# A change to a kernel

A Trainium2 kernel in Tile. Each change is traced through the code before it is run; then its result is given, and at the end why.

## The inputs

From the reference program:

~~~python
kernel_name = 'mk_gnn_resnorm_d1_gnn_r8_91c47e'
~~~

The reference program's inputs, by name, type and shape:

~~~text
x: float32 [6250, 128]
src: int32 [106250]
dst: int32 [106250]
edge_attr_64: float32 [106250, 64]
edge_weight: float32 [106250]
node_vec: float32 [6250]
L0_gnn_time_w: float32 [32]
L0_gnn_time_b: float32 [32]
L0_gnn_Wq1: float32 [128, 128]
L0_gnn_bq1: float32 [128]
L0_gnn_Wk1: float32 [128, 128]
L0_gnn_bk1: float32 [128]
L0_gnn_Wv1: float32 [128, 128]
L0_gnn_bv1: float32 [128]
L0_gnn_We1: float32 [96, 128]
L0_gnn_Ws1: float32 [128, 128]
L0_gnn_bs1: float32 [128]
L0_gnn_Wq2: float32 [128, 128]
L0_gnn_bq2: float32 [128]
L0_gnn_Wk2: float32 [128, 128]
L0_gnn_bk2: float32 [128]
L0_gnn_Wv2: float32 [128, 128]
L0_gnn_bv2: float32 [128]
L0_gnn_We2: float32 [96, 128]
L0_gnn_Ws2: float32 [128, 128]
L0_gnn_bs2: float32 [128]
L0_gnn_bn_g: float32 [128]
L0_gnn_bn_b: float32 [128]
~~~

## The kernel

This version passes the check below. Parts that the changes do not touch are left out, as marked.

~~~python
from contextlib import ExitStack
import concourse.bass as bass
import concourse.tile as tile
from concourse import mybir
from concourse._compat import with_exitstack
F32 = mybir.dt.float32
I32 = mybir.dt.int32
AF = mybir.ActivationFunctionType
OP = mybir.AluOpType
AX = mybir.AxisListType
P = 128
D = 128
H = 2
C = D // H
MSG = 64
TD = 32
ED = TD + MSG
GT = 4
GE = GT * P
LOG_GE = 9
RW = MSG + 3
# ... lines 22 to 34 left out
T = 8
CE = T * P
NN = P // H
NQ = 4
GN = NN // NQ
GH = P // NQ
QE = CE // NQ
NC = 104
NG = NQ * NC
EW = ED + 1
BITS = 8
PAD = 1 << 13
EC = ED + 2 * BITS
FW = 1 + D + EC
APART = 2.0 ** 120
# ... lines 50 to 55 stand in the diff
            time_w, time_b, conv1, conv2, bn_g, bn_b, out):
    nc = tc.nc
    N = x.shape[0]
    E = src.shape[0]
    NB = -(-N // P)
    NP = NB * P
    NF = N // P
    NR = N - NF * P
    EP = next(p for p in range(P, 0, -1) if E % p == 0)
    EC = E // EP
    G = E // GE + NB
    const = ctx.enter_context(tc.tile_pool(name="const", bufs=1))
    dram = ctx.enter_context(tc.tile_pool(name="dram", bufs=1, space=bass.MemoryType.DRAM))
# ... lines 69 to 80 left out
    before = const.tile([P, P], F32, name="before")
    nc.vector.tensor_scalar(before, jp, 0.0, None, op0=OP.is_gt)
# ... lines 83 to 87 left out
    nc.vector.tensor_scalar(row1, row, 1.0, None, op0=OP.add)
    def bcast(name, ap, n):
        t = const.tile([P, n], F32, name=name)
        nc.sync.dma_start(t, bass.AP(tensor=ap.tensor, offset=ap.offset, ap=[[0, P], [1, n]]))
# ... lines 92 to 96 left out
    order = ctx.enter_context(ExitStack())
    op = order.enter_context(tc.tile_pool(name="order", bufs=1))
# ... lines 99 to 115 left out
    for c, w in ((1, conv1), (2, conv2)):
# ... lines 117 to 120 left out
        for i, m in enumerate("kvs"):
            nc.sync.dma_start(wkvs[:, i, :], w["W" + m])
            b = w["b" + m]
            nc.sync.dma_start(bkvs[:, i, :], bass.AP(tensor=b.tensor, offset=b.offset, ap=[[0, P], [1, D]]))
# ... lines 125 to 128 left out
        nc.vector.tensor_scalar(bqs, bq, 1.0 / C ** 0.5, None, op0=OP.mult)
        wt[c] = (wq, bqs, wkvs, bkvs, we)
    tw = bcast("tw", time_w, TD)
    tb = bcast("tb", time_b, TD)
# ... lines 133 to 136 left out
    step = RW * GT * (-(-64 // GT))
    zeros = op.tile([P, step], F32, name="zeros")
    nc.gpsimd.memset(zeros, 0.0)
    for s in range(0, span, step):
        n = min(step, span - s)
# ... lines 142 to 149 left out
    nc.vector.tensor_scalar(lo1, lo_i, 1.0, None, op0=OP.add)
    srcf = op.tile([EP, EC], F32, name="srcf")
    nc.vector.tensor_copy(srcf, srci)
    with tc.tile_pool(name="ow", bufs=2) as ow, tc.tile_pool(name="ops", bufs=1, space=bass.MemoryType.PSUM) as ops:
        per = op.tile([EP, NB], F32, name="per")
        for b in range(NB):
            oh = ow.tile([EP, EC], F32, name="oh")
            nc.vector.tensor_scalar(oh, hi, float(b), None, op0=OP.is_equal, op1=OP.add, accum_out=per[:, b:b + 1])
# ... lines 158 to 162 left out
        nc.vector.tensor_scalar(ng_i, tot, float(GE - 1), None, op0=OP.add)
# ... lines 164 to 168 left out
        nc.vector.tensor_tensor_scan(sgi, ones[:, :NB], ng, 0.0, OP.mult, OP.add)
# ... lines 170 to 172 left out
        nc.vector.scalar_tensor_tensor(off, sg[:EP], float(GE), pre, op0=OP.mult, op1=OP.add)
# ... lines 174 to 177 left out
        for b in range(NB):
            nc.vector.scalar_tensor_tensor(blk, gi, sg[:, b:b + 1], blk, op0=OP.is_ge, op1=OP.add)
        rows = const.tile([P, G], I32, name="rows")
        nc.vector.tensor_scalar(rows, blk, float(P), row, op0=OP.mult, op1=OP.add)
        same = const.tile([P, G], F32, name="same")
# ... lines 183 to 185 left out
        nc.vector.tensor_scalar(fresh, same, 1.0, -LOWEST, op0=OP.subtract, op1=OP.mult)
        posf = op.tile([EP, EC], F32, name="posf")
        nc.vector.memset(posf, -1.0)
        for b in range(NB):
# ... lines 190 to 192 left out
            nc.vector.tensor_tensor_scan(run, ones[:EP, 0:1].to_broadcast([EP, EC]), oh, off[:, b:b + 1],
                                         OP.mult, OP.add)
# ... lines 195 to 200 left out
    def project(c, b0, n, hT, kv_d, qt_d, work, psum):
# ... lines 202 to 206 left out
        nc.scalar.activation(qs[:, :n].rearrange("p b n -> p (b n)"), pq[:, :n * P], AF.Identity, bias=bqs,
                             scale=1.0 / C ** 0.5)
# ... lines 209 to 218 left out
    with tc.tile_pool(name="pw", bufs=2) as pw, tc.tile_pool(name="pps", bufs=2, space=bass.MemoryType.PSUM) as pps:
        for b0 in range(0, NB, 4):
            n = min(4, NB - b0)
            pt = pps.tile([P, GE], F32, name="pt")
# ... lines 223 to 229 left out
    with tc.tile_pool(name="rw", bufs=3) as rwp:
# ... lines 231 to 267 left out
    def conv(c, kv_d, qt_d, agg_d):
        we = wt[c][4]
        w = 2 * D + (c == 1)
        with ExitStack() as cs:
            load = cs.enter_context(tc.tile_pool(name=f"load{c}", bufs=3))
            work = cs.enter_context(tc.tile_pool(name=f"work{c}", bufs=3))
# ... lines 274 to 276 left out
            p_pt = cs.enter_context(tc.tile_pool(name=f"p_pt{c}", bufs=2, space=bass.MemoryType.PSUM))
# ... lines 278 to 325 left out
            def back(g, qt, kve, kt, mask):
# ... lines 327 to 348 left out
                for h in range(H):
                    nc.scalar.activation(s[:, h, :], s[:, h, :], AF.Exp, bias=neg[:, h:h + 1],
                                         accum_out=sums[:, h:h + 1])
                    pp = p_pt.tile([P, GT, P], F32, name="pp")
                    for t in range(GT):
                        nc.tensor.transpose(pp[:, t, :], s[:, h, t * P:(t + 1) * P], ident)
                    pt = work.tile([P, GT, P], F32, name="pt")
# ... lines 356 to 370 left out
                res = work.tile([P, D], F32, name="res")
# ... lines 372 to 380 left out
    with ExitStack() as bs:
        one = bs.enter_context(tc.tile_pool(name="bn1", bufs=1))
        pw = bs.enter_context(tc.tile_pool(name="bnw", bufs=2))
        pps = bs.enter_context(tc.tile_pool(name="bnp", bufs=2, space=bass.MemoryType.PSUM))
        hT = one.tile([P, NP], F32, name="hT")
        for b0 in range(0, NB, 4):
# ... lines 387 to 390 left out
            pt = pps.tile([P, GE], F32, name="pt")
# ... lines 392 to 404 left out
        scale = one.tile([P, 1], F32, name="scale")
# ... lines 406 to 413 left out
    with tc.tile_pool(name="ln", bufs=2) as ln:
        nb = 7
        for b0 in range(0, NB, nb):
# ... lines 417 to 422 left out
            mean = ln.tile([P, nb], F32, name="mean")[:, :n]
# ... lines 424 to 441 left out
def load_features(nc, pl, x, node_vec):
    N = x.shape[0]
    NF = N // P
    NR = N - NF * P
    rows = pl.rows = pl.hT[:, :NF * (1 + D)].rearrange("p (b d) -> p b d", d=1 + D)
    pl.cuts = list(zip(range(0, NF, 12), [*range(12, NF, 12), NF]))
# ... lines 448 to 453 left out
def pass_features(nc, pl, dram, N):
    NF = pl.rows.shape[1]
    pl.xv_d = dram.tile([N, 1 + D], F32, name="xv_d")
    to = pl.xv_d[:NF * P, :].rearrange("(p b) d -> p b d", b=NF)
# ... lines 458 to 463 left out
def room(nc, pl, const, c, w, brief=None):
    wq, wk = ((brief or const).tile([P, D], F32, name=f"{name}{c}") for name in ("fwq", "fwk"))
    web, ws = (const.tile([P, D], F32, name=f"{name}{c}") for name in ("fwe", "fws"))
    bq, bk = (const.tile([P, 1], F32, name=f"{name}{c}") for name in ("fbq", "fbk"))
    nc.gpsimd.memset(web[:32], 0.0)
    pl.raw[c] = (wq, wk, web, bq, bk)
    pl.web[c] = web
    pl.ws[c] = ws
# ... lines 472 to 480 left out
    nc.sync.dma_start(t, bass.AP(tensor=ap.tensor, offset=ap.offset, ap=[[0, P], [1, n]]))
    return t
def load_others(nc, pl, const, conv2, bn_g, bn_b):
    for i, (to, ap) in enumerate(pl.later):
# ... lines 485 to 487 left out
    pl.bs2 = broadcast(nc, const, "fbs2", conv2["bs"], D)
    yield
    pl.bng = load_column(nc.sync, const, "fbng", bn_g)
    pl.bnb = load_column(nc.sync, const, "fbnb", bn_b)
    yield
def matrices(nc, pl, c, const, bank, brief=None):
    wq, wk, web, bq, bk = pl.raw[c]
    turned = []
    for i, w in enumerate((wq, wk, web)):
        pt = bank()
        nc.tensor.transpose(pt, w, pl.ident)
        t = (brief or const).tile([P, P], F32, name=f"ftr{c}{i}")
        if i < 2:
            nc.scalar.copy(t, pt)
        else:
            nc.vector.memset(t, 0.0)
            nc.vector.tensor_copy(t[:, :ED], pt[:, P - EW:P - 1])
            nc.vector.tensor_copy(t[:, ED:EW], bk)
        turned.append(t)
        yield
    wqt, wkt, wett = turned
    for i, kt in enumerate((wkt, wett)):
        for h in range(H):
            r = slice(h * C, (h + 1) * C)
            pm = bank()
            nc.tensor.matmul(pm, wqt[r, :], kt[r, :], start=True, stop=True)
            a = const.tile([P, P], F32, name=f"fm{c}{h}{i}")
            nc.scalar.activation(a, pm, AF.Copy, scale=-1.0 / C ** 0.5)
            pb = bank()
            nc.tensor.matmul(pb[:, 0:1], kt[r, :], bq[r, :], start=True, stop=True)
            b = const.tile([P, 1], F32, name=f"fb{c}{h}{i}")
            nc.vector.tensor_scalar(b, pb[:, 0:1], -1.0 / C ** 0.5, None, op0=OP.mult)
            pl.mats[c].append((a, b))
            yield
    if c == 0:
        pl.mats[c].append((pl.ws[0], pl.bs1))
def codes(nc, pl, const, mw, bank):
# ... lines 525 to 528 left out
    nc.vector.tensor_scalar(cn[:, ED:ED + BITS], bits, 0.0, APART, op0=OP.not_equal, op1=OP.mult)
    nc.vector.tensor_scalar(cn[:, ED + BITS:EC], bits, 0.0, APART, op0=OP.is_equal, op1=OP.mult)
    pt = bank()
    nc.tensor.transpose(pt, cn, pl.ident)
    pl.code = const.tile([P, P], F32, name="fcode")
    nc.vector.tensor_copy(pl.code, pt)
def tables(nc, pl, c, fT, b0, work, bank):
    o = work.tile([P, GE, H, 2], F32, name="fo", tag="fo", bufs=1)
    for i, (a, b) in enumerate(pl.mats[c]):
        pg = bank()
        pl.step = nc.tensor.matmul(pg, a, fT, start=True, stop=True)
        if i == 2 * H:
            skip = work.tile([P, GE], F32, name="fskip", tag="fskip", bufs=1)
            nc.scalar.activation(skip, pg, AF.Identity, bias=b)
            nc.scalar.dma_start(pl.skip_d[:, b0 * GE:(b0 + 1) * GE], skip)
        elif i < H:
            nc.scalar.activation(o[:, :, i, 0], pg, AF.Identity, bias=b)
        else:
            nc.vector.scalar_tensor_tensor(
                o[:, :, i - H, 1].rearrange("p (b n) -> p b n", n=P), pg.rearrange("p (b n) -> p b n", n=P), b,
                pl.code[:, None, :].to_broadcast([P, GE // P, P]), op0=OP.add, op1=OP.add)
        if i == 2 * H - 1:
            nc.scalar.dma_start(pl.tab_d[c][:, b0 * GE:(b0 + 1) * GE], o)
        yield
def turn_features(nc, pl, mp, N):
    xT = pl.xT
    NF = pl.rows.shape[1]
    nc.vector.memset(xT[:, N:], 0.0)
    lanes = xT[:, :NF * P].rearrange("d (p b) -> d b p", b=NF)
    for b0 in range(0, NF, 4):
        n = min(4, NF - b0)
        px = mp.tile([P, 4, P], F32, name="fpx")
        for i in range(n):
            nc.tensor.transpose(px[:, i], pl.rows[:, b0 + i, 1:], pl.ident)
        eng = nc.scalar.copy if b0 // 4 % 2 else nc.vector.tensor_copy
        eng(lanes[:, b0:b0 + n], px[:, :n])
    if N > NF * P:
        px = mp.tile([P, 4, P], F32, name="fpx")
        nc.tensor.transpose(px[:, 0], pl.rest[:, 1:], pl.ident)
        nc.vector.tensor_copy(xT[:, NF * P:N], px[:, 0, :N - NF * P])
@with_exitstack
def ordered(ctx: ExitStack, tc: tile.TileContext, pl, x, dst, edge_attr_64, conv2, bn_g, bn_b, out):
    nc = tc.nc
    N = x.shape[0]
# ... lines 573 to 575 left out
    ident, wv, web, tw, tb = pl.ident, pl.wv, pl.web, pl.tw, pl.tb
    const = ctx.enter_context(tc.tile_pool(name="fconst", bufs=1))
    dram = ctx.enter_context(tc.tile_pool(name="fdram", bufs=1, space=bass.MemoryType.DRAM))
    h_d = dram.tile([N + NN, D], F32, name="h_d")
    hn_d = dram.tile([N, D], F32, name="hn_d")
    at_round = [0]
    stats = const.tile([P, -(-N // GE), 6], F32, name="fstats")
    res_d = dram.tile([NP, D], F32, name="res_d")
    enc_d = dram.tile([NC, P, T * TD], F32, name="enc_d")
    et_d = dram.tile([NC, EC, CE], F32, name="et_d")
    xT = pl.xT = const.tile([P, NP], F32, name="fxT")
    def bounds(j):
        return max(0, N - GN * (NG - j)), min(N - GN if j % NQ else N - NN, GN * j)
# ... lines 589 to 597 left out
    def targets():
# ... lines 599 to 601 left out
        for i in range(1, NQ):
            nc.vector.tensor_scalar(lane[:, 2:3], lane[:, 0:1], GH * i - 0.5, -float(GH), op0=OP.is_gt, op1=OP.mult)
# ... lines 604 to 611 left out
        pg = pl.bank().rearrange("p (i c) -> p i c", c=P)
# ... lines 613 to 616 left out
        nc.vector.tensor_scalar(none, pg[:, 1, :NC], float(H), own, op0=OP.mult, op1=OP.is_le)
        nc.vector.tensor_scalar(target, pg[:, 0, :NC], float(H), own, op0=OP.mult, op1=OP.add)
        nc.vector.scalar_tensor_tensor(target, none, float(P), target, op0=OP.mult, op1=OP.add)
    AHEAD = 4
    SINGLE, LATE = 43, 85
    def encoded(j):
        return j - 3 if SINGLE <= j < LATE else j - 2
    RAW = 6
    hidden = list(range(-(-N // GE)))
    def conv(c, extra, first_blocks=None):
        cs = ExitStack()
        load = cs.enter_context(tc.tile_pool(name=f"fload{c}", bufs=6 if c else AHEAD + 3))
        work = cs.enter_context(tc.tile_pool(name=f"fwork{c}", bufs=2))
        small = cs.enter_context(tc.tile_pool(name=f"fsmall{c}", bufs=3))
# ... lines 631 to 638 stand in the diff
        outgoing = []
        def send(n=1):
            for _ in range(min(n, len(outgoing))):
                to, rows = outgoing.pop(0)
                nc.sync.dma_start(to, rows)
        groups = [slice(g * GH, (g + 1) * GH) for g in range(NQ)]
        norm = [None, None, None]
        done = []
        def fetch(k):
            s = ch[k] = Plan()
            s.behind = ch.get(k - 1)
            if c:
                send()
            s.nb = []
            for j in range(NQ * k, NQ * k + NQ):
# ... lines 654 to 660 stand in the diff
            else:
                e0 = k * CE + whole * P
                nc.vector.memset(f[:, whole:], 0.0)
                nc.sync.dma_start(f[:, :whole, attr], edge_attr_64[k * CE:e0, :].rearrange("(t p) d -> p t d", p=P))
                nc.sync.dma_start(f[:E - e0, whole, attr], edge_attr_64[e0:, :])
            if c:
                nc.vector.memset(f[:, :, D + EW:1 + D + EW], 1.0)
            else:
                bits = small.tile([P, T, BITS], I32, name="fbits")
                nc.vector.tensor_tensor(bits, pl.dsts[:, :, k:k + 1].to_broadcast([P, T, BITS]),
                                        pl.bitm[:, None, :].to_broadcast([P, T, BITS]), OP.bitwise_and)
                nc.vector.tensor_scalar(f[:, :, D + EW:D + EW + BITS], bits, 0.0, None, op0=OP.is_equal)
                nc.vector.tensor_scalar(f[:, :, D + EW + BITS:], bits, float(NN), None, op0=OP.min)
            s.tab = load.tile([P, NN * H, 2], F32, name="ftab")
            for g, r in enumerate(groups):
                nc.sync.dma_start(s.tab[:, r], pl.tab_d[c][:, bass.ds(s.nb[g], GN)].rearrange("p n h w -> p (n h) w"))
            if c == 0:
                s.skip = load.tile([P, NN], F32, name="fsk", bufs=AHEAD + 4)
                nc.sync.dma_start(s.skip, pl.skip_d[:, bass.ds(s.nb[0], NN)])
            if c:
                s.z = load.tile([P, T, TD], F32, name="fz", bufs=AHEAD)
# ... lines 682 to 688 stand in the diff
            f = ch[k].f
            for t in rows:
                if k == NC - 1 and t > whole:
                    continue
                row = nc.gpsimd.indirect_dma_start(
                    out=f[:, t, (1 if c else 0):1 + D], out_offset=None, in_=(h_d[:N, :] if k < RAW else hn_d) if c else pl.xv_d,
                    in_offset=bass.IndirectOffsetOnAxis(ap=pl.srcs[:, t, k:k + 1], axis=0))
                if behind is not None:
                    tc.add_manual_dep(row.ins, behind.ins.name, together, reason="the row gathers of a chunk keep TensorE's pace")
                    behind = None
        shape = [P, T, TD]
        def lead(k):
            return 3 if c else AHEAD
        def yield_first(bring):
            if not c:
                bring(range(T))
                return
            bring(range(5))
            bring(range(5, T), pl.step)
            first_blocks()
        def hide(n):
            step = None
            for b0 in hidden[:n]:
                step = put_rows(hn_d, b0, *turned_rows(b0, small.tile([P, GE // P, P], F32, name="fhn", bufs=4)))
            del hidden[:n]
            return step
        args, turned = [], []
        def encode(k):
            s = ch[k]
            if not args:
                args.append(work.tile([P, 2, T, TD], F32, name="farg"))
            arg = args[0][:, len(args) - 1]
            args.append(k)
            rel = work.tile([P, T], F32, name="frel")
# ... lines 723 to 726 left out
            nc.vector.tensor_scalar(turn, arg, INV_2PI, 0.25, op0=OP.mult, op1=OP.add)
            nc.vector.tensor_scalar(turn, turn, ROUND, ROUND, op0=OP.add, op1=OP.subtract)
            for part in (PI_A, PI_B, PI_C):
                nc.vector.scalar_tensor_tensor(arg, turn, -part, arg, op0=OP.mult, op1=OP.add)
            nc.vector.tensor_scalar(arg, arg, -3 * HALF_PI, HALF_PI, op0=OP.max, op1=OP.min)
        def sine():
            arg, *of = args
            args.clear()
            z = work.tile([P, 2, T, TD], F32, name="fzs")
            nc.scalar.activation(z[:, :len(of)], arg[:, :len(of)], AF.Sin, bias=qpi)
            turned.extend((k, z[:, i]) for i, k in enumerate(of))
        def place():
            for k, z in turned:
                nc.vector.tensor_copy(ch[k].f[:, :, 1 + D:1 + D + TD], z)
                nc.sync.dma_start(enc_d[k].rearrange("p (t d) -> p t d", d=TD), z)
            turned.clear()
        def turn_in(k, u):
            s = ch[k]
            if u == 0:
                s.ft = work.tile([P, CE], F32, name="fft")
                if c == 0:
                    s.et = work.tile([EC, CE], F32, name="fet")
# ... lines 749 to 758 stand in the diff
            for t in range(4):
                last = nc.tensor.transpose(pe[:EC, t * P:(t + 1) * P], s.f[:, u * 4 + t, 1 + D:], ident)
            nc.scalar.copy(s.et[:, u * GE:(u + 1) * GE], pe[:EC])
            if u:
                nc.sync.dma_start(et_d[k], s.et)
            return last
        def score(k):
            s = ch[k]
            n = len(window(k, 0)) * P
            s.ps = p_s.tile([P, GE], F32, name="fps")[:, :n]
            todo = []
            for g, r in enumerate(groups):
                tiles, at = window(k, g), 0
                for own in (False, True):
                    part = [t for t in tiles if (t >= 0) == own]
                    for i in range(2 if part else 0):
                        todo.append((at, g, r, s if own else s.behind, i, tiles.index(part[0]) * P, part[0] % T * P, len(part) * P))
                        at += len(part) * P
            steps = []
            for _, _, r, of, i, to, at, n in sorted(todo, key=lambda one: one[:2]):
                kd = EC if i else D
                steps.append(nc.tensor.matmul(s.ps[r, to:to + n], s.tab[:kd, r, i], (of.et if i else of.ft)[:kd, at:at + n],
                                              start=i == 0, stop=i == 1))
            half, step = steps[NQ - 1], steps[-1]
            return half, step
        def lowest(k):
            s = ch[k]
            low = small.tile([P, 1], F32, name="flow")
            nc.vector.tensor_reduce(low, s.ps, AX.X, OP.min)
            s.bias = small.tile([P, 1], F32, name="fm")
            nc.vector.tensor_scalar(s.bias, low, HIGHEST, None, op0=OP.min)
        def weigh(k):
            s = ch[k]
            s.s = work.tile([P, GE], F32, name="fs")
            nc.scalar.activation(s.s[:, :s.ps.shape[1]], s.ps, AF.Exp, bias=s.bias, scale=-1.0)
        def turn_weights(k):
            s = ch[k]
            s.pt = work.tile([P, GE], F32, name="fpt")
            n = len(window(k, 0))
# ... lines 798 to 810 stand in the diff
            for t in range(n):
                for g, r in enumerate(groups):
                    i = tiles[g][t]
                    f = (s if i >= 0 else s.behind).f
                    steps.append(nc.tensor.matmul(s.pa[r], s.pt[:, t * P + g * GH:t * P + (g + 1) * GH],
                                                  f[:, i % T, 1:1 + D + EW], start=t == 0, stop=t == n - 1))
            return steps[3], steps[7], steps[-1]
        def divide(k):
            s = ch[k]
            inv = small.tile([P, 1], F32, name="finv")
            nc.vector.tensor_scalar(inv, s.pa[:, D + ED:], 1e-30, None, op0=OP.max)
            nc.vector.reciprocal(inv, inv)
            s.a = small.tile([P, D + EW], F32, name="fa", bufs=2)
            nc.vector.tensor_scalar(s.a, s.pa, inv, None, op0=OP.mult)
            s.sel = small.tile([P, P], F32, name="fsel", bufs=2)
            nc.vector.tensor_scalar(s.sel, place_of, target[:, k:k + 1], None, op0=OP.is_equal)
        def normalise(k):
            rows = ch[k].f[:, :, 1:1 + D]
            for i, op in enumerate((OP.mult, OP.add)):
                nc.vector.tensor_tensor(rows, rows, pl.spread[:, None, i].to_broadcast([P, T, D]), op)
            nc.vector.tensor_scalar(rows, rows, 0.0, None, op0=OP.max)
        def finish_turn(k):
# ... lines 833 to 861 stand in the diff
                if k == NC - 1:
                    send(len(outgoing))
                    nc.sync.dma_start(hT[:, N - NN:N], res)
                else:
                    outgoing.append((hT[:, bass.ds(s.nb[0], NN)], res))
                    send()
                if k == NC - 1:
                    pr = pl.bank()[:NN, :P]
                    nc.tensor.transpose(pr, res, ident)
                    rows = small.tile([NN, P], F32, name="fhl", bufs=1)
                    nc.vector.tensor_copy(rows, pr)
                    nc.sync.dma_start(h_d[N - NN:N, :], rows)
                return
            k0 = max(i for i in STARTS if i <= k)
            g = k - k0
            n = next(i for i in (*STARTS, NC) if i > k) - k0
            if g == 0:
                norm[:] = [lnp.tile([NN, LG, D], F32, name="fy"), lnp.tile([NN, LG], F32, name="fvar"), []]
            y, var, where = norm
# ... lines 881 to 887 stand in the diff
            nc.scalar.activation(sq, y[:, g], AF.Square, accum_out=var[:, g:g + 1])
            if g == n - 1:
                nc.vector.tensor_scalar(var[:, :n], var[:, :n], 1.0 / D, EPS, op0=OP.mult, op1=OP.add)
                nc.scalar.activation(var[:, :n], var[:, :n], AF.Sqrt)
                if k < NC - 2:
                    spare = small.tile([1, 1], F32, name="fspare", bufs=2)
                    nc.scalar.activation(spare, pl.ones[0:1, 0:1], AF.Exp)
                nc.vector.reciprocal(var[:, :n], var[:, :n])
                for i, at_ in enumerate(where):
                    done.append((k0 + i, at_, y[:, i], var[:, i:i + 1]))
        def store(j, at, rows, scale):
            o = small.tile([NN, D], F32, name="fout", bufs=6)
            nc.scalar.activation(o, rows, AF.Copy, scale=scale)
            if j == NC - 1:
                outgoing.append((out[N - NN:N, :], o))
                return
            outgoing.append((out[bass.ds(at, NN), :], o))
# ... lines 905 to 915 stand in the diff
                    for j in coming:
                        gather(j, rows, behind)
                for j in coming:
                    fetch(j)
                if not c:
                    send()
                elif not coming:
                    send(2)
                if k == -lead(-NC):
                    yield_first(bring)
                elif k < -1 and c:
                    for t in range(0, T, 2):
                        bring((t, t + 1), hide(1) if t else None)
                elif k < -1:
                    bring(range(T))
                elif not filling:
                    bring(range(1), ended)
# ... lines 933 to 939 stand in the diff
                    bring((2,), step)
                place()
                if on(k - 2):
                    divide(k - 2)
                if c == 0 and k == NC + 1:
                    at_round[0] = k
# ... lines 946 to 952 stand in the diff
                if on(k - 2):
                    step = finish_turn(k - 2)
                if k >= -1 and not filling:
                    bring((3,), step)
                step = turn_in(k + 1, 0) if on(k + 1) else None
                if k >= -1:
                    bring(range(5) if filling else (4,), step)
                if on(k):
                    weigh(k)
                step = turn_in(k + 1, 1) if on(k + 1) else None
                if k >= -1:
                    bring((5,), step)
                if not c:
                    send()
                for j in (k + 2, k + 3):
                    if c == 0 and on(j) and encoded(j) == k:
                        encode(j)
                        if not SINGLE <= j < LATE:
                            sine()
                if k >= 0:
                    at_round[0] = k
                    if c and hidden:
                        hide(4 if k == 0 else 3)
                    else:
# ... lines 977 to 990 stand in the diff
                if k >= -1:
                    for t, step in zip((6, 7), steps):
# ... lines 993 to 1000 stand in the diff
                    send(len(outgoing))
                score(last - 1)
                turn_weights(last - 2)
                divide(last - 3)
                lowest(last - 1)
                weigh(last - 1)
                finish_turn(last - 3)
                turn_in(last, 0)
                attributes(last - 1)
                finish(last - 3)
                put()
                gather_sums(last - 2)
                turn_weights(last - 1)
                divide(last - 2)
                finish_turn(last - 2)
                attributes(last)
                gather_sums(last - 1)
                finish(last - 2)
                put()
                turn_in(last, 1)
                score(last)
                divide(last - 1)
                finish_turn(last - 1)
                lowest(last)
                weigh(last)
                turn_weights(last)
                finish(last - 1)
                put()
                gather_sums(last)
                divide(last)
                finish_turn(last)
                finish(last)
            at_round[0] = 2 * NC
            for _ in extra:
                pass
            for rows in done:
                store(*rows)
            send(len(outgoing))
    NT = NP // GE
    with tc.tile_pool(name="fpw", bufs=2) as pw:
        with tc.tile_pool(name="ftp", bufs=3, space=bass.MemoryType.PSUM) as mp, tc.manual_schedule():
# ... lines 1042 to 1050 left out
        def turned_rows(b0, rows=None):
            r0 = b0 * GE
            n = -(-min(GE, N - r0) // P)
            pt = pl.bank().rearrange("p (b d) -> p b d", d=P)
            for i in range(n):
                step = nc.tensor.transpose(pt[:, i], hT[:, r0 + i * P:r0 + (i + 1) * P], ident)
            if rows is None:
                rows = pw.tile([P, GE // P, P], F32, name="fhr", bufs=2)
            nc.vector.tensor_copy(rows[:, :n], pt[:, :n])
            return rows, step
        def put_rows(to, b0, rows, step):
# ... lines 1062 to 1064 left out
            if full:
                nc.sync.dma_start(to[r0:r0 + full * P, :].rearrange("(b p) d -> p b d", p=P), rows[:, :full])
            left = n - full * P
            for a, b in ((0, left // 16 * 16), (left // 16 * 16, left)):
                if a < b:
                    nc.sync.dma_start(to[r0 + full * P + a:r0 + full * P + b, :], rows[a:b, full])
            return step
        def rest():
            def second():
                yield from load_others(nc, pl, const, conv2, bn_g, bn_b)
                yield from matrices(nc, pl, 1, const, lambda: pl.bank()[:, :P])
# ... lines 1076 to 1078 left out
            for b0 in range(1, NT):
                yield from tables(nc, pl, 0, xT[:, b0 * GE:(b0 + 1) * GE], b0, pw, lambda: pl.bank())
# ... lines 1081 to 1086 left out
            for b0, k in enumerate(needs):
                while at_round[0] < 3 + k:
# ... lines 1089 to 1094 left out
            while at_round[0] < 2 * NC:
# ... lines 1096 to 1103 left out
        nc.vector.tensor_scalar(std, moments[:, 1:], EPS, None, op0=OP.add)
        nc.scalar.activation(std, std, AF.Sqrt)
        scale = pl.scale = const.tile([P, 1], F32, name="fscale")
        nc.vector.reciprocal(scale, std)
        nc.vector.tensor_mul(scale, scale, pl.bng)
        shift = pl.shift = const.tile([P, 1], F32, name="fshift")
        nc.vector.tensor_mul(shift, scale, moments[:, 0:1])
        nc.vector.tensor_sub(shift, pl.bnb, shift)
        def residual(b0):
# ... lines 1113 to 1122 left out
            pg = pl.bank().rearrange("p (b d) -> p b d", d=D)
# ... lines 1124 to 1128 left out
        def block(b0):
            res = residual(b0)
            next(res)
            yield from tables(nc, pl, 1, hT[:, b0 * GE:(b0 + 1) * GE], b0, pw, lambda: pl.bank())
            next(res, None)
            yield
        def relu(b0):
            r = slice(b0 * GE, (b0 + 1) * GE)
            nc.scalar.activation(hT[:, r], hT[:, r], AF.Relu, bias=shift, scale=scale)
# ... lines 1138 to 1140 left out
        with tc.tile_pool(name="fpp2", bufs=3, space=bass.MemoryType.PSUM) as pp, tc.manual_schedule():
            pl.bank = lambda: pp.tile([P, GE], F32, name="fpg")
# ... lines 1143 to 1159 left out
def tile_gnn_resnorm(ctx: ExitStack, tc: tile.TileContext, x, src, dst, edge_attr_64, edge_weight, node_vec,
                     time_w, time_b, conv1, conv2, bn_g, bn_b, out):
    nc = tc.nc
    N = x.shape[0]
    E = src.shape[0]
    keep = ctx.enter_context(tc.tile_pool(name="keep", bufs=1))
# ... lines 1166 to 1169 left out
    with tc.tile_pool(name="plan", bufs=1) as pl, tc.tile_pool(name="planw", bufs=2) as mw, \
            tc.tile_pool(name="planp", bufs=2, space=bass.MemoryType.PSUM) as pp, tc.manual_schedule():
# ... lines 1172 to 1178 left out
        got.raw, got.web, got.ws, got.mats = {}, {}, {}, ([], [])
# ... lines 1180 to 1187 left out
        def rows(eng, to, flat, n, parts=((0, 96), (96, NC - 1)), end=None):
# ... lines 1189 to 1197 left out
        for i, at in enumerate((-3 * P - 1, P)):
# ... lines 1199 to 1201 left out
        for to, ap in room(nc, got, keep, 0, conv1, pl):
            nc.scalar.dma_start(to, ap)
        got.bs1 = load_column(nc.scalar, keep, "fbs1", conv1["bs"])
        got.wv = [keep.tile([P, D], F32, name=f"fwv{c}") for c in (0, 1)]
# ... lines 1206 to 1223 left out
        def bank():
            return pp.tile([P, P], F32, name="fpt")
        def wide():
            return pp.tile([P, GE], F32, name="fpx")
# ... lines 1228 to 1230 left out
        def columns(t, to):
# ... lines 1232 to 1235 left out
            for t0 in range(0, T, 4):
                pt = pp.tile([P, 4, NC], F32, name="fpx")
# ... lines 1238 to 1247 left out
        px = pp.tile([1, NQ, P], F32, name="ppick", bufs=1)
        py = pp.tile([1, NQ, P], F32, name="ppick2", bufs=1)
# ... lines 1250 to 1260 left out
        at = starts.rearrange("a c i -> a (c i)")
# ... lines 1262 to 1271 left out
        nc.vector.scalar_tensor_tensor(most[:, :first], ahead[:, :first], 0.0, nbf[:, :first], op0=OP.add, op1=OP.is_ge,
                                       accum_out=edge[:, 0:1])
# ... lines 1274 to 1279 left out
        nc.vector.scalar_tensor_tensor(most[:, 0:NQ], ends[:, 0], 0.0, nbf[:, first:NG], op0=OP.add, op1=OP.is_ge,
                                       accum_out=edge[:, 3:4])
        nc.vector.scalar_tensor_tensor(most[:, 0:NQ - 1], ends[:, 1, :NQ - 1], 0.0, nbf[:, first + 1:NG], op0=OP.add,
                                       op1=OP.is_lt, accum_out=edge[:, 4:5])
        for i, (of, limit, op) in enumerate(((nbf[:, first - 1:first], N - NN - GN - 0.5, OP.is_lt),
                                             (nbf[:, first - NQ:first - NQ + 1], N - NN + 0.5, OP.is_gt),
                                             (nbf[:, first - 1:first], N - GN + 0.5, OP.is_gt),
                                             (at[:, first:first + 1], N - NN - 0.5, OP.is_lt))):
# ... lines 1288 to 1310 left out
        pt = wide()
# ... lines 1312 to 1329 left out
def launch_program(arrays):
# ... lines 1331 to 1334 left out
    for name, a in arrays.items():
        a = np.ascontiguousarray(a)
        given[f"in_{name}"] = a
        args[name] = nc.dram_tensor(f"in_{name}", a.shape, mybir.dt.from_np(a.dtype), kind="ExternalInput").ap()
# ... lines 1339 to 1349 left out
~~~

## The check

Each version is built for the chip and then run in the instruction-level simulator with its race detector on. The run must end, and the outputs must be finite and agree with the reference within bounds. A version can fail by a data race, a semaphore race, a deadlock, NaN or inf, wrong values, a read of memory that it has not written, or a refusal by the build. The simulator fills memory that was never written with NaN and refuses most reads of bytes that still belong to an earlier tile. Tile gives a tile its slot at its first write; tiles of one tag take their slots in the order in which the code first writes them, while other ready work may be reordered; a deadlock over slots is found when the kernel is built.

## Change 1, to the kernel above

~~~diff
--- before.py
+++ after.py
@@ -50,6 +50,7 @@
 HIGHEST = 2.0 ** 119
 LG = 2
 SWITCH = NC - 3
+STEADY = NC - 8
 STARTS = (*range(0, NC - 2, LG), NC - 2, NC - 1)
 @with_exitstack
 def general(ctx: ExitStack, tc: tile.TileContext, x, src, dst, edge_attr_64, edge_weight, node_vec,
@@ -631,8 +632,14 @@
         lnp = cs.enter_context(tc.tile_pool(name="fln", bufs=2)) if c else None
         p_tr = cs.enter_context(tc.tile_pool(name=f"fp_tr{c}", bufs=4, space=bass.MemoryType.PSUM))
         p_s = cs.enter_context(tc.tile_pool(name=f"fp_s{c}", bufs=2, space=bass.MemoryType.PSUM))
-        p_a = cs.enter_context(tc.tile_pool(name=f"fp_a{c}", bufs=2, space=bass.MemoryType.PSUM))
+        p_a = cs.enter_context(tc.tile_pool(name=f"fp_a{c}", bufs=1 if c else 2, space=bass.MemoryType.PSUM))
+        p_o = cs.enter_context(tc.tile_pool(name="fp_o", bufs=1, space=bass.MemoryType.PSUM)) if c else None
         pl.bank = lambda: p_tr.tile([P, GE], F32, name="fpg", tag="tr")
+        joined = p_o.tile([P, 4, P], F32, name="fpo") if c else None
+        waiting = []
+        def then(step):
+            step() if not pl.later_copies else waiting.append(step)
+        pl.later_copies = False
         together = mybir.DependencyInfo(mybir.DependencyClass.Sync, mybir.DependencyReason.DATA)
         ets = [pl.xT[:EC, i * CE:(i + 1) * CE] for i in range(AHEAD + 2)]
         ch = {}
@@ -654,7 +661,7 @@
                 lo, hi = bounds(j)
                 s.nb.append(lo if lo == hi else N - GN * (NG - j) if j >= NG - NQ else
                             nc.sync.value_load(pl.nbs[0:1, j:j + 1], min_val=lo, max_val=hi))
-            s.f = f = load.tile([P, T, FW], F32, name="ff")
+            s.f = f = load.tile([P, T, FW], F32, name="ff", bufs=AHEAD + 3)
             attr = slice(1 + D + TD, D + EW)
             if k < NC - 1:
                 nc.sync.dma_start(f[:, :, attr], edge_attr_64[k * CE:(k + 1) * CE, :].rearrange("(t p) d -> p t d", p=P))
@@ -682,7 +689,7 @@
                 nc.sync.dma_start(s.z, enc_d[k].rearrange("p (t d) -> p t d", d=TD))
                 s.et = ets[k % len(ets)]
                 nc.sync.dma_start(s.et, et_d[k])
-                s.r = load.tile([NN, D], F32, name="fr", bufs=7)
+                s.r = load.tile([NN, D], F32, name="fr", bufs=9)
                 nc.sync.dma_start(s.r, res_d[bass.ds(s.nb[0], NN), :])
                 send()
         def gather(k, rows, behind=None):
@@ -749,10 +756,11 @@
             px = p_tr.tile([P, GE], F32, name="fpx", tag="tr")
             for t in range(4):
                 last = nc.tensor.transpose(px[:, t * P:(t + 1) * P], s.f[:, u * 4 + t, 1:1 + D], ident)
+            to = s.ft[:, u * GE:(u + 1) * GE]
             if c and k < RAW:
-                nc.scalar.activation(s.ft[:, u * GE:(u + 1) * GE], px, AF.Relu, bias=pl.shift, scale=pl.scale)
+                then(lambda: nc.scalar.activation(to, px, AF.Relu, bias=pl.shift, scale=pl.scale))
             else:
-                nc.scalar.copy(s.ft[:, u * GE:(u + 1) * GE], px)
+                then(lambda: nc.scalar.copy(to, px))
             if c:
                 return last
             pe = p_tr.tile([P, GE], F32, name="fpe", tag="tr")
@@ -798,13 +806,14 @@
             pp = p_tr.tile([P, GE], F32, name="fppt", tag="tr")
             for t in range(n):
                 last = nc.tensor.transpose(pp[:, t * P:(t + 1) * P], s.s[:, t * P:(t + 1) * P], ident)
-            nc.scalar.copy(s.pt[:, :n * P], pp[:, :n * P])
+            then(lambda: nc.scalar.copy(s.pt[:, :n * P], pp[:, :n * P]))
             return last
         def gather_sums(k):
             s = ch[k]
             bank = p_a.tile([P, 2, 2 * P], F32, name="fpa")
             s.pa = bank[:, 0, :D + EW]
-            s.po = bank[:, 1].rearrange("p (i n) -> p i n", i=2)
+            s.po = joined[:, :2] if c else bank[:, 1].rearrange("p (i n) -> p i n", i=2)
+            s.product = joined[:NN, 2] if c else s.po[:, 0]
             tiles = [window(k, g) for g in range(NQ)]
             n = len(tiles[0])
             steps = []
@@ -833,29 +842,30 @@
             s = ch[k]
             nc.tensor.matmul(s.po[:, 0], s.a[:, :D], s.sel, start=True, stop=True)
             step = nc.tensor.matmul(s.po[:, 1], s.a[:, EW:], s.sel, start=True, stop=True)
-            s.at = small.tile([P, 2, P], F32, name="fat", bufs=2)
-            nc.vector.tensor_copy(s.at, s.po)
+            def copy():
+                s.at = small.tile([P, 2, P], F32, name="fat", bufs=2)
+                nc.vector.tensor_copy(s.at, s.po)
+            then(copy)
             return step
         def product(k):
-            po, at = ch[k].po, ch[k].at
+            at = ch[k].at
             if c == 0:
-                nc.tensor.matmul(po[:, 0], wv[c], at[:, 0], start=True, stop=False)
-                nc.tensor.matmul(po[:, 0], web[c], at[:, 1], start=False, stop=True)
+                nc.tensor.matmul(ch[k].product, wv[c], at[:, 0], start=True, stop=False)
+                nc.tensor.matmul(ch[k].product, web[c], at[:, 1], start=False, stop=True)
                 return
             at = at.rearrange("p i (n h) -> p i n h", h=H)
             for h in range(H):
                 r = slice(h * C, (h + 1) * C)
-                nc.tensor.matmul(po[:NN, 0, r], at[:, 0, :, h], wv[c][:, r], start=True, stop=False)
-                nc.tensor.matmul(po[:NN, 0, r], at[:, 1, :, h], web[c][:, r], start=False, stop=True)
+                nc.tensor.matmul(ch[k].product[:, r], at[:, 0, :, h], wv[c][:, r], start=True, stop=False)
+                nc.tensor.matmul(ch[k].product[:, r], at[:, 1, :, h], web[c][:, r], start=False, stop=True)
         def finish(k):
             product(k)
             complete(k)
         def complete(k):
             s = ch.pop(k)
-            po = s.po
             if c == 0:
                 res = small.tile([P, NN], F32, name="fres")
-                heads = po[:, 0].rearrange("p (n h) -> p n h", h=H)
+                heads = s.product.rearrange("p (n h) -> p n h", h=H)
                 for h in range(H):
                     r = slice(h * C, (h + 1) * C)
                     nc.vector.tensor_add(res[r], heads[r, :, h], s.skip[r])
@@ -881,7 +891,7 @@
             where.append(s.nb[0])
             res = small.tile([NN, D], F32, name="fres")
             mean = small.tile([NN, 1], F32, name="fmean")
-            nc.vector.scalar_tensor_tensor(res, po[:NN, 0], 1.0, s.r, op0=OP.mult, op1=OP.add, accum_out=mean)
+            nc.vector.scalar_tensor_tensor(res, s.product, 1.0, s.r, op0=OP.mult, op1=OP.add, accum_out=mean)
             nc.vector.tensor_scalar(mean, mean, -1.0 / D, None, op0=OP.mult)
             nc.vector.tensor_scalar(y[:, g], res, mean, None, op0=OP.add)
             sq = small.tile([NN, D], F32, name="fsq")
@@ -905,11 +915,70 @@
         def pull(gen, n):
             for _ in range(n):
                 next(gen, None)
+        def attributes(k):
+            nc.vector.tensor_copy(ch[k].f[:, :, 1 + D:1 + D + TD], ch[k].z)
+        def steady(k, held):
+            def on(j):
+                return 0 <= j < NC
+            fetch(k + lead(k))
+            gather(k + lead(k), range(T), held)
+            early, waiting[:] = waiting[:], []
+            for step in early:
+                step()
+            if on(k - 1):
+                lowest(k - 1)
+            if on(k - 3):
+                divide(k - 3)
+            if on(k - 1):
+                weigh(k - 1)
+            if on(k - 5):
+                complete(k - 5)
+            pl.later_copies = True
+            if on(k - 2):
+                gather_sums(k - 2)
+            score(k)
+            if on(k - 4):
+                product(k - 4)
+            if on(k - 1):
+                turn_weights(k - 1)
+            if on(k - 3):
+                finish_turn(k - 3)
+            turn_in(k + 1, 0)
+            held = turn_in(k + 1, 1)
+            pl.later_copies = False
+            if k < RAW:
+                normalise(k)
+            attributes(k)
+            at_round[0] = k
+            if hidden:
+                hide(4 if k == 0 else 3)
+            else:
+                pull(extra, (3 if k == 3 else 2) if k < 6 else 1)
+            if done:
+                store(*done.pop(0))
+            return held
+        def catch_up(k):
+            for step in waiting:
+                step()
+            waiting.clear()
+            lowest(k)
+            weigh(k)
+            complete(k - 4)
+            finish(k - 3)
+            divide(k - 2)
+            finish_turn(k - 2)
+            finish(k - 2)
+            gather_sums(k - 1)
         with cs, tc.manual_schedule():
-            ended = None
+            ended = held = None
             for k in range(-lead(-NC), NC - 2 if c else NC + 3):
                 def on(j):
                     return 0 <= j < NC
+                if c and 0 <= k <= STEADY:
+                    held = steady(k, held)
+                    if k == STEADY:
+                        catch_up(k)
+                    continue
                 coming = [j for j in range(k + lead(k - 1), k + lead(k) + 1) if on(j)]
                 filling = c and k == -1
                 def bring(rows, behind=None):
@@ -933,7 +1002,7 @@
                 half, scored = score(k) if on(k) else (None, None)
                 if k >= -1 and not filling:
                     bring((1,), half)
-                if on(k - 3) and k <= SWITCH:
+                if not c and on(k - 3) and k <= SWITCH:
                     product(k - 3)
                 step = turn_weights(k - 1) if on(k - 1) else None
                 if k >= -1 and not filling:
@@ -946,7 +1015,7 @@
                     pull(extra, 2)
                 if on(k):
                     lowest(k)
-                if on(k - 3) and k <= SWITCH:
+                if not c and on(k - 3) and k <= SWITCH:
                     complete(k - 3)
                 elif not c:
                     send()
@@ -977,14 +1046,14 @@
                         pull(extra, (3 if k == 3 else 2) if c and k < 6 else 2 if k < 4 or k > 96 else 1)
                 if len(args) == 3:
                     sine()
-                if on(k - 2) and k >= SWITCH:
+                if on(k - 2) and (c or k >= SWITCH):
                     finish(k - 2)
                 elif not c:
                     send()
                 if c and on(k):
                     if k < RAW:
                         normalise(k)
-                    nc.vector.tensor_copy(ch[k].f[:, :, 1 + D:1 + D + TD], ch[k].z)
+                    attributes(k)
                 for _ in range(min(len(done), 2 if k > NC - 6 else 1)):
                     store(*done.pop(0))
                 *steps, ended = gather_sums(k - 1) if on(k - 1) else (None, None, None)
@@ -993,8 +1062,6 @@
                         bring((t,), step)
             if c:
                 last = NC - 1
-                def attributes(k):
-                    nc.vector.tensor_copy(ch[k].f[:, :, 1 + D:1 + D + TD], ch[k].z)
                 def put():
                     while done:
                         store(*done.pop(0))
~~~

### Trace

1. The diff, hunk by hunk.
 - `STEADY = NC - 8` = 96.
 - Pools for c=1: `fp_a1` drops from 2 PSUM banks to 1. A new pool `fp_o` holds one tile `joined`, [P,4,P] F32. New `waiting`, `then` and `pl.later_copies`.
 - `ff` gets 7 slots for both convs; `fr` goes from 7 to 9.
 - The copies of `turn_in`, `turn_weights` and `finish_turn` go through `then`.
 - `s.po` and `s.product` lie in `joined` for c=1. `product` and `complete` use `s.product`.
 - New `steady` and `catch_up`; `attributes` moves up from the tail. For c=1, trips 0..96 use `steady`, and 97..101 use the old body with `finish(k - 2)`.

2. PSUM space. For c=1, `p_tr` 4 + `p_s` 2 + `p_a` 1 + `p_o` 1 = 8 banks. `joined` is 4*128*4 = 2048 bytes, one bank. For c=0 it is 4+2+2 = 8. This fits.

3. SBUF. c=1 gains one `ff` of 8*241*4 = 7712 bytes and two `fr` of 512 bytes. The whole total cannot be formed from the printed lines.

4. Do deferred closures catch the wrong variable? `to`, `px`, `pp`, `s` and `n` are locals of one call and are not rebound afterwards (`pe` is a separate name). `waiting[:]` is emptied before `early` runs, while `later_copies` is False. The closures are sound.

5. Is `ft` written before it is read? At k=-1, `turn_in(0, ·)` copies at once. In steady 0, `turn_in(1, ·)` defers; steady 1 flushes both copies before `score(1)`. `fft` has 2 slots: ft(k) is first written at the start of steady k and takes the slot of ft(k-2), last read by `score(k-1)` as `behind`. Closed.

6. `fpt`: `turn_weights(k-1)` in steady k defers; steady k+1 flushes, then `gather_sums(k-1)` reads. Closed. `fat`: `finish_turn(k-3)` in steady k is copied at the start of steady k+1, where `product(k-3)` reads it. The order holds.

7. Does `p_a` with one slot cycle on itself? In steady k, `divide(k-3)` reads the bank before `gather_sums(k-2)` writes it. `catch_up(96)` runs `divide(94)` before `gather_sums(95)`. Trip 97 runs `divide(95)` before `gather_sums(96)`. In the tail, `divide(100)`, `divide(101)` and `divide(102)` precede the gathers of 101, 102 and 103. No cycle.

8. `joined`, steady 50: `complete(45)` reads plane 2, then `product(46)` writes it, then `finish_turn(47)` writes planes 0 and 1. The start=True of `finish_turn` clears written-bits over the bank, but the Trainium skill (PSUM) says bits only, not data, so plane 2 survives until `complete(46)` in steady 51. Inside `product`, head 0 finishes its two matmuls before head 1 starts. No accumulation group is open across a clear. Tile orders engines within one tensor's bank.

9. `ff` with 7 slots: steady k fetches k+3 while `gather_sums(k-2)` still reads k-2 and k-3, so k-3..k+3 is exactly 7. `fr`: fetch k+3 and `complete(k-5)`, so k-5..k+3 is exactly 9. `fz`: k..k+3 is 4, and `attributes(k-1)` precedes. `ets` has 6 entries: chunk k+3 replaces k-3, last read by `score(k-2)`. All fit.

10. `p_tr` with 4 slots: at the end of steady k, three tiles await deferred copies (`fppt` of k-1 and two `fpx` of k+1). `hide` uses the fourth, and each `turned_rows` copies out before the next. `tables` consumes each bank before its yield. Whether `residual` keeps a bank across its yield lies in omitted lines. Nothing printed makes a cycle.

11. Raw and normalised rows: `turn_in(k+1)` reads raw rows in steady k, and `normalise(k+1)` comes in steady k+1. The gather of chunk 6 from `hn_d` stands at trip 3, after `hide` of 4, 3 and 3, the same pace as the old body.

12. Chunk coverage: steady 96 does `complete(91)`. `catch_up(96)` completes 92, 93 and 94. Trips 97..101 finish 95..99, and the tail 100..103. No chunk is lost or doubled.

13. What of the layer-norm slots `fy` and `fvar` in `lnp`, bufs=2? `STARTS` gives pairs (90,91), (92,93), (94,95). In steady, `complete` of an odd chunk appends two entries to `done`, and one `store(*done.pop(0))` follows per trip. Steady 94: `complete(89)`, store 88. Steady 95: `complete(90)`, store 89, `done` empty. Steady 96: `complete(91)` appends 90 and 91, store 90. So `done` = [91] on entering `catch_up`.

14. `catch_up` stores nothing. `complete(92)` opens a new `fy`, in the slot of pair (88,89), which is fully stored. `complete(93)` makes `done` = [91, 92, 93]. `complete(94)` inside `finish(94)` has g == 0 and opens a third `fy`. The two slots hold (90,91) and (92,93). Pair (90,91) still has its reader `store(91)`, whose first chance is the end of trip 97.

15. Can something release it earlier? The release of (90,91) follows all its accessors, and `store(91)` is a ScalarE activation emitted after trip 97's other work. In code order, the first write of `y` for chunk 94 precedes `store(91)`, and so does the ScalarE `Square` reading that `y`. VectorE waits for the slot, ScalarE's `Square` waits for VectorE, and `store(91)` stands behind it. That is a cycle if `tc.manual_schedule()` keeps the written order, as its name says. Only moving `store(91)` forward as ready work would open it.

16. The backlog persists. Trip 97 finishes 95 and stores only 91. Trip 98's `finish(96)` opens another pair while 92 and 93 are unstored, needing the slot of (92,93). The tail, by contrast, calls `put()` after each finish through `finish(last - 1)`.

17. Weighing. The data flow, PSUM bits and other slot counts close. The fault found is the `fy`/`fvar` slot cycle at `complete(94)` in `catch_up`, met while building. It depends on the written order being kept; if ready work overtakes, the version would likely give right values. The forecast is a deadlock over slots.

Verdict before the run: it deadlocks (chance of passing: 30 in 100).

### Result

The version deadlocked.

~~~text
DeadlockException: Deadlock detected!
Tile fy_33715 (needed by I-33721, InstTensorScalarPtr from kernel.py::896) is waiting for a slot of tag 'fy' (without tag= or offset=, a tile's tag is its name) of pool 'fln' (bufs=2); all of that tag's slots are held by fy_33453, fy_33675.
If the tiles on a line above must be live at the same time, raise bufs= for their tag or give some of them another tag.
  line 1415, in kernel: nc, given = launch_program(inputs)
  line 1408, in launch_program: with tile.TileContext(nc) as tc:
~~~

## Trying a fix

Step 14 found it: `I-33721` (line 896) is the `y` write of `complete(94)`; `fy_33453` and `fy_33675`, holding the two `fln` slots, are pairs (90,91) and (92,93). Emptying `done` before `finish(k - 2)` releases both and also clears the backlog of step 16.

~~~diff
--- before.py
+++ after.py
@@ -968,4 +968,6 @@
             divide(k - 2)
             finish_turn(k - 2)
+            while done:
+                store(*done.pop(0))
             finish(k - 2)
             gather_sums(k - 1)
~~~

The loop stores 91, 92 and 93 before chunk 94 takes its `fy`. Trips 97 to 101 then store 94; 95; 96 and 97; none; 98 and 99, each ahead of the slot's next owner. The burst leaves at most four unsent `fout` tiles against six slots, and each later `fetch` sends two. No space is added. The remaining risk is a race or wrong value that the deadlock hid. Chance of passing: 84 in 100.

The patched version passed the check.

The pass confirms that `catch_up` closes once `done` is emptied before chunk 94; on a chip the patched version was not run. It cures the fault: the three stores were owed anyway, and no wait is added beyond their written place, ahead of chunk 94's completion. The deferred copies and the joined bank stay. `bufs=3` for `fln` would be another place to mend, untested.

## Why change 1 failed

The deciding rule combines code and message: a tag has two slots, and the first pair's last reader is written behind the third tile's first write under `tc.manual_schedule()`. In the kernel before the change the same `norm[:] = [lnp.tile(...)]` line was protected by the stores in each trip, and by `put()` in the tail.

On a chip. The build stops while the instructions are being ordered, so no program exists and nothing reaches a chip.

The trace in hindsight. Steps 13 to 15 decided it. Step 13 holds, and the slot count of step 14 and the cycle of step 15 hold too, but steps 14 and 15 place `store(91)` slightly too late: in trip 97 the stores stand before `gather_sums(96)` and its gathers, not after all the other work. They still stand well after `catch_up(96)`, so the cycle is the same. Step 15 rested on a guess from the name `tc.manual_schedule()`; the result supports it, since no store overtook. Step 16's later backlog was not run; the patched version lacks it, because 92 and 93 are stored in `catch_up` and 94 and 95 in trips 97 and 98. Step 3's open space total is settled by the pass, since the patch leaves `ff` at 7 and `fr` at 9. The deferred copies also stay in the patched version, so step 10's doubt about left-out lines of `residual` is answered for this check: no cycle over `p_tr` slots was found.

To carry over. When a change adds a hand-over block that completes several chunks in a row, replay the queue of pending stores into it and count the tiles those stores still read against `bufs`, placing each store in written order under a manual schedule.
